# A change to a kernel

A Trainium2 kernel in Tile. Each change is traced through the code before it is run; then its result is given, and at the end why.

## The inputs

From the reference program:

~~~python
kernel_name = 'mk_prb_d1_jaxref_r4_77c99b'
_drawn_inputs = setup_inputs
def setup_inputs(seed: int=0):
    np.random.seed(seed)
    _w = jnp.asarray
    def _L0_attn_setup():
        import jax, jax.numpy as jnp
        import numpy as np
        B, N, D = (2, 512, 256)
        H, WS = (16, 128)
        DH = D // H
        HALF = WS // 2
        key = jax.random.key(seed)
        ks = jax.random.split(key, 5)
        return {'x': jax.random.normal(ks[0], (B, N, D), dtype=jnp.float32), 'Wqkv': jax.random.normal(ks[1], (D, 3 * D), dtype=jnp.float32) * 0.02, 'bqkv': jax.random.normal(ks[2], (3 * D,), dtype=jnp.float32) * 0.02, 'Wout': jax.random.normal(ks[3], (D, D), dtype=jnp.float32) * 0.02, 'bout': jax.random.normal(ks[4], (D,), dtype=jnp.float32) * 0.02}
    _L0_attn_in = _L0_attn_setup()
    def _L0_ffn_setup():
        import jax, jax.numpy as jnp
        import numpy as np
        NEG_INF = -1e+30
        def _moe_forward(x, router_w, router_b, w1, b1, w2, b2, top_k=2):
            B, S, D = x.shape
            E = router_w.shape[1]
            logits = jnp.einsum('bsd,de->bse', x, router_w) + router_b
            top_vals, top_idx = jax.lax.top_k(logits, top_k)
            keep = jax.nn.one_hot(top_idx, E, dtype=logits.dtype).sum(-2) > 0
            sparse_logits = jnp.where(keep, logits, NEG_INF)
            gating = jax.nn.softmax(sparse_logits, axis=-1)
            xf = x.reshape(-1, D)
            gf = gating.reshape(-1, E)
            h = jax.nn.relu(jnp.einsum('td,edh->eth', xf, w1) + b1[:, None, :])
            y = jnp.einsum('eth,ehd->etd', h, w2) + b2[:, None, :]
            out = jnp.einsum('etd,te->td', y, gf)
            return out.reshape(B, S, D)
        key = jax.random.key(seed)
        ks = jax.random.split(key, 5)
        B, S, D, E, H = (2, 512, 256, 8, 1024)
        scale = 0.02
        return {'x': jax.random.normal(ks[0], (B, S, D), dtype=jnp.float32), 'router_w': jax.random.normal(ks[1], (D, E), dtype=jnp.float32) * scale, 'router_b': jnp.zeros((E,), dtype=jnp.float32), 'w1': jax.random.normal(ks[2], (E, D, H), dtype=jnp.float32) * scale, 'b1': jnp.zeros((E, H), dtype=jnp.float32), 'w2': jax.random.normal(ks[3], (E, H, D), dtype=jnp.float32) * scale, 'b2': jnp.zeros((E, D), dtype=jnp.float32)}
    _L0_ffn_in = _L0_ffn_setup()
    _d = {'L0_attn_x': _L0_attn_in['x'], 'L0_attn_Wqkv': _L0_attn_in['Wqkv'], 'L0_attn_bqkv': _L0_attn_in['bqkv'], 'L0_attn_Wout': _L0_attn_in['Wout'], 'L0_attn_bout': _L0_attn_in['bout'], 'L0_ffn_router_w': _L0_ffn_in['router_w'], 'L0_ffn_router_b': _L0_ffn_in['router_b'], 'L0_ffn_w1': _L0_ffn_in['w1'], 'L0_ffn_b1': _L0_ffn_in['b1'], 'L0_ffn_w2': _L0_ffn_in['w2'], 'L0_ffn_b2': _L0_ffn_in['b2']}
    _x0 = _d['L0_attn_x']
    _d['L0_attn_x'] = jax.random.normal(jax.random.fold_in(jax.random.key(seed), 1), (8, 512, 256), dtype=_x0.dtype)
    del _x0
    return _d
def setup_inputs(seed=0):
    import zlib
    import numpy as np
    out = dict(_drawn_inputs(seed))
    spreads = {'L0_ffn_router_b': (0.0, 0.303), 'L0_ffn_b1': (0.0, 0.537), 'L0_ffn_b2': (0.0, 0.1)}
    factors = {'L0_attn_Wqkv': 6.085, 'L0_attn_bqkv': 7.665, 'L0_attn_Wout': 5.009, 'L0_attn_bout': 2.933}
    for name, (base, spread) in spreads.items():
        noise = np.random.default_rng([zlib.crc32(name.encode()), seed]).standard_normal(out[name].shape)
        drawn = base * np.exp(spread * noise) if base else spread * noise
        out[name] = jnp.asarray(drawn.astype(out[name].dtype))
    for name, factor in factors.items():
        out[name] = (out[name] * factor).astype(out[name].dtype)
    return out
~~~

## The kernel

This version passes the check below. Parts that the changes do not touch are left out, as marked.

~~~python
from contextlib import ExitStack, nullcontext
import concourse.bass as bass
import concourse.tile as tile
from concourse import mybir
from concourse.ap import dram_disjoint_views
from concourse.bass import ts
from concourse.masks import make_identity
from concourse._compat import with_exitstack
F32 = mybir.dt.float32
BF16 = mybir.dt.bfloat16
I32 = mybir.dt.int32
AF = mybir.ActivationFunctionType
ALU = mybir.AluOpType
AX = mybir.AxisListType
PSUM = bass.MemoryType.PSUM
DRAM = bass.MemoryType.DRAM
ORDER = mybir.DependencyInfo(mybir.DependencyClass.NoSync, mybir.DependencyReason.DATA)
@with_exitstack
def kernel_body(
    ctx: ExitStack,
# ... lines 21 to 32 left out
    out: bass.AP,
):
    nc = tc.nc
    B, N, D = x.shape
    E, _, HID = w1.shape
    P = 128
    NH, DH, HALF = 16, 16, 64
    KC = D // P
# ... lines 41 to 46 stand in the diff
    TILES = (TOPK * B * N + E * (TS - 1)) // TS
    SURE = TILES - 2
    THIRD = 44
    LN_EPS = 1e-5
    QSCALE = DH ** -0.5
    NEG = -1e30
    const = ctx.enter_context(tc.tile_pool(name="const", bufs=1))
    rows = ctx.enter_context(tc.tile_pool(name="rows", bufs=1))
    wpool = ctx.enter_context(tc.tile_pool(name="wpool", bufs=2))
    spool = ctx.enter_context(tc.tile_pool(name="spool", bufs=3))
# ... lines 57 to 64 stand in the diff
    dram = ctx.enter_context(tc.tile_pool(name="dram", bufs=1, space=DRAM))
    dr = ctx.enter_context(tc.tile_pool(name="dr", bufs=2, space=DRAM))
    ps_c = ctx.enter_context(tc.tile_pool(name="ps_c", bufs=2, space=PSUM))
    ps_t = ctx.enter_context(tc.tile_pool(name="ps_t", bufs=1, space=PSUM))
    ps_a = ctx.enter_context(tc.tile_pool(name="ps_a", bufs=1, space=PSUM))
    ps_m = ctx.enter_context(tc.tile_pool(name="ps_m", bufs=3, space=PSUM))
    pe_last = []
    def pe(op):
        if pe_last:
            tc.add_manual_dep(op.ins, pe_last.pop(), ORDER, reason="order of PE")
        pe_last.append(op.ins.name)
        return op
    def matmul(*args, **kwargs):
        return pe(nc.tensor.matmul(*args, **kwargs))
    def transpose(*args):
        return pe(nc.tensor.transpose(*args))
    xd = dram.tile([B * N, D], F32, tag="xd", name="xd")
    gd = dram.tile([1 + NA * TOPK * P, 1], F32, tag="gd", name="gd")
    b1d = dram.tile([E, P, HC], F32, tag="b1d", name="b1d")
    ctx.enter_context(
# ... lines 85 to 92 left out
    for b in range(B):
        if b % 2 == 0:
            pair = wpool.tile(
                [P, 2, NT, D], F32, tag=("w1", "w2")[b // 2 % 2], name=f"x_{b}"
            )
        xt[b] = pair[:, b % 2]
        nc.sync.dma_start(out=xt[b], in_=x[b].rearrange("(t p) d -> p t d", p=P))
    braw = const.tile([6, A, 32], F32, tag="braw", name="braw")
    for s in range(3):
        nc.scalar.dma_start(
            out=braw[2 * s : 2 * s + 2],
            in_=bqkv[s * D : (s + 1) * D].rearrange("(a i r) -> i a r", i=2, r=32),
        )
    rw = const.tile([P, KC, 32], F32, tag="rw", name="rw")
    nc.gpsimd.memset(rw.rearrange("p k e -> p (k e)"), 0.0)
    nc.scalar.dma_start(out=rw[:, :, 0:E], in_=router_w.rearrange("(k p) e -> p k e", p=P))
# ... lines 109 to 115 stand in the diff
    wo = const.tile([P, 2, D], F32, tag="wo", name="wo")
    bo = const.tile([P, D], F32, tag="bo", name="bo")
    def load_others():
        nc.sync.dma_start(out=b1raw, in_=b1.rearrange("e (c p) -> (e c) p", p=P))
        nc.sync.dma_start(
            out=wv, in_=wqkv[:, 2 * D : 3 * D].rearrange("(k p) m -> p k m", p=P)
        )
        for a in range(A):
            nc.sync.dma_start(
                out=wo[32 * a : 32 * a + 32],
                in_=wout[64 * a : 64 * a + 64].rearrange("(i r) m -> r i m", r=32),
            )
        nc.sync.dma_start(out=bo, in_=bout.partition_broadcast(P))
# ... lines 129 to 131 left out
    ident = const.tile([P, P], F32, tag="ident", name="ident")
    make_identity(nc, ident)
    col_i = const.tile([P, P], I32, tag="col_i", name="col_i")
    nc.gpsimd.iota(col_i, pattern=[[1, P]], base=0, channel_multiplier=0)
    cols = const.tile([P, P, 16], BF16, tag="cols", name="cols")
    one = const.tile([1, 1], F32, tag="one", name="one")
    nc.vector.memset(one, 1.0)
    nc.scalar.activation(one, one, AF.Sqrt)
    nc.scalar.copy(cols, col_i.unsqueeze(2).to_broadcast([P, P, 16]))
    num_i = const.tile([P, 2], I32, tag="num_i", name="num_i")
    nc.gpsimd.iota(num_i, pattern=[[P, 2]], base=0, channel_multiplier=1)
    place_i = const.tile([P, 1], I32, tag="place_i", name="place_i")
    nc.gpsimd.iota(place_i, pattern=[[0, 1]], base=0, channel_multiplier=1)
    desc = const.tile([P, E], F32, tag="desc", name="desc")
    for e in range(E):
        nc.gpsimd.memset(desc[:, e : e + 1], float(E - e))
    for k in range(KC):
        for s in range(2):
            nc.gpsimd.tensor_copy(
                wqk[:, k, s],
                raw[:, k, ts(s, D)].rearrange("p (a i r) -> p i a r", i=2, r=32),
# ... lines 153 to 155 left out
    after = const.tile([P, P], BF16, tag="after", name="after")
    nc.gpsimd.memset(after, -1.0)
    nc.gpsimd.affine_select(
        out=after, in_=after, pattern=[[-1, P]], compare_op=ALU.is_ge, fill=0.0,
        base=0, channel_multiplier=1,
    )
    goon = const.tile([P, E, NA], BF16, tag="goon", name="goon")
    nc.gpsimd.memset(goon.rearrange("p e n -> p (e n)"), 1.0)
# ... lines 164 to 228 stand in the diff
            nc.scalar.copy(wide_b[:, i, :], bqk[:, 2, i : i + 1].to_broadcast([P, P]))
        yield
        pm = ps_m.tile([P, 512], F32, tag="m", name="bo_")
        for i in range(2):
            matmul(pm[:, 0:D], wide_b[:, i, :], wo[:, i, :], start=(i == 0), stop=(i == 1))
        nc.vector.tensor_add(bo, bo, pm[:, 0:D])
        yield
    b1T = const.tile([P, E * HC], F32, tag="b1T", name="b1T")
    def turn_b1():
        pm = ps_m.tile([P, 512], F32, tag="m", name="b1ps")
        transpose(pm[:, 0 : E * HC], b1raw, ident[: E * HC, : E * HC])
        nc.scalar.copy(b1T, pm[:, 0 : E * HC])
# ... lines 241 to 246 left out
    hn = const.tile([P, NA * TOPK, 2], BF16, tag="hn", name="hn")
    colb = const.tile([P, (TILES + 1) // 2 * 2], BF16, tag="colb", name="colb")
    def columns():
# ... lines 250 to 252 left out
        for i in range(2):
            nc.vector.tensor_scalar(hn[:, :, i], col[:, 0 : NA * TOPK], 1.0, None, ALU.add)
        nc.vector.tensor_copy(colb, col_i[:, 0 : (TILES + 1) // 2 * 2])
    mv = const.tile([P, NA, 3], F32, tag="mv", name="mv")
    rstd = const.tile([P, NA], F32, tag="rstd", name="rstd")
    shift = const.tile([P, NA], F32, tag="shift", name="shift")
    lg = const.tile([P, NA, E], F32, tag="lg", name="lg")
    xnT, xns, turned, early = {}, {}, {}, {}
    def stats(b: int):
        for h in range(2):
            n = b * NT + 2 * h
# ... lines 264 to 267 left out
    def variances(lo: int, hi: int):
        c = slice(lo * NT, hi * NT)
        var = wk.tile([P, (hi - lo) * NT], F32, tag="var", name=f"var_{lo}")
        tmp = wk.tile([P, (hi - lo) * NT], F32, tag="tmp", name=f"tmp_{lo}")
        nc.vector.tensor_scalar(var, mv[:, c, 2], 1.0 / D, LN_EPS, ALU.mult, ALU.add)
        early[lo] = var, tmp
    def root(lo: int):
        var, tmp = early[lo]
        nc.scalar.activation(tmp, var, AF.Sqrt)
    def inverse(lo: int, hi: int):
        c = slice(lo * NT, hi * NT)
        var, tmp = early.pop(lo)
        r = rstd[:, c]
        nc.vector.reciprocal(r, tmp)
        nc.vector.tensor_mul(tmp, r, r)
        nc.vector.scalar_tensor_tensor(tmp, tmp, -0.5, var, ALU.mult, ALU.mult)
        nc.vector.scalar_tensor_tensor(r, tmp, 1.5, r, ALU.add, ALU.mult)
        nc.vector.scalar_tensor_tensor(shift[:, c], mv[:, c, 1], -1.0, r, ALU.mult, ALU.mult)
    def norm(u: int, by_dve: bool):
        b, h = u // 2, u % 2
        if h == 0:
            xns[b] = io.tile([P, NT, D], F32, tag="xn", name=f"xn_{b}")
            xnT[b] = rows.tile([P, KC, N], F32, tag=f"r{b}", name=f"xnT_{b}")
        for t in (2 * h, 2 * h + 1):
            i = b * NT + t
            if by_dve and t % 2 == 1:
                nc.vector.tensor_scalar(
                    xns[b][:, t, :], xt[b][:, t, :], rstd[:, i : i + 1], shift[:, i : i + 1],
                    ALU.mult, ALU.add,
                )
            else:
                nc.scalar.activation(
                    xns[b][:, t, :], xt[b][:, t, :], AF.Identity, bias=shift[:, i : i + 1],
                    scale=rstd[:, i : i + 1],
                )
        if h == 1:
            nc.sync.dma_start(
                out=xd[b * N : (b + 1) * N].rearrange("(t p) d -> p t d", p=P), in_=xns[b]
            )
        if u % 3 < 2:
            pm = ps_c.tile([P, 2, KC, P], F32, tag="c", name=f"xt_{u}")
        else:
            pm = ps_a.tile([P, 2, KC, P], F32, tag="av", name=f"xt_{u}")
        for n in range(2):
            for k in range(KC):
                transpose(pm[:, n, k, :], xns[b][:, 2 * h + n, ts(k, P)], ident)
        turned[u] = pm
    def keep(u: int, by_act: bool):
        b, h = u // 2, u % 2
        to = xnT[b][:, :, ts(h, 2 * P)].rearrange("p k (n q) -> p k n q", n=2)
        of = turned.pop(u).rearrange("p n k q -> p k n q")
        if by_act:
            nc.scalar.copy(to, of)
        else:
            nc.vector.tensor_copy(to, of)
    wide = {}
    early_tile = o_pool.tile([P, 2, N], F32, tag="o", name="early")
    scratch = early_tile.rearrange("p j q -> p (j q)")
    def logits(b: int):
        pm = ps_m.tile([P, 512], F32, tag="m", name=f"lg_{b}")
        for k in range(KC):
            for t in range(NT):
                matmul(
                    pm[32 * t : 32 * t + 32, 0:P], rw[:, k, :], xnT[b][:, k, ts(t, P)],
                    start=(k == 0), stop=(k == KC - 1), skip_group_check=True,
                )
        wide[b] = pm
    def keep_logits(b: int):
        pm = wide[b]
        wide[b] = scratch[:, ts(b % 2, P)]
        nc.scalar.copy(wide[b], pm[:, 0:P])
    def turn_logits(b: int):
        pm = ps_m.tile([P, 512], F32, tag="m", name=f"lt_{b}")
        transpose(pm[:, 0:P], wide.pop(b), ident)
        wide[b] = pm
    def add_bias(b: int):
        pm = wide.pop(b)
        nc.vector.tensor_add(
            lg[:, b * NT : (b + 1) * NT, :],
            pm[:, 0:P].rearrange("p (t e) -> p t e", e=32)[:, :, 0:E],
            rb.unsqueeze(1).to_broadcast([P, NT, E]),
        )
    tok = const.tile([P, TILES], I32, tag="tok", name="tok")
    dest = const.tile([P, TILES], I32, tag="dest", name="dest")
    gate = const.tile([P, TILES], I32, tag="gate", name="gate")
    eid = const.tile([P, TILES], I32, tag="eid", name="eid")
    filled = const.tile([P, 1], I32, tag="filled", name="filled")
# ... lines 355 to 362 stand in the diff
        n = (hi - lo) * NT
        full = [P, n, E]
        def over(t):
            return t.unsqueeze(2).to_broadcast(full)
        pr = wk.tile([P, n], F32, tag="small", name=f"small_{lo}")
        pri, l2 = (
            scratch[:, (2 + m) * P : (2 + m) * P + n * E].rearrange("p (n e) -> p n e", e=E)
            for m in range(2)
        )
        for k, src in enumerate((lg[:, c], l2)):
# ... lines 373 to 375 left out
            nc.vector.tensor_tensor(pri, src, over(mx), ALU.is_equal)
            yield
            nc.vector.tensor_mul(pri, pri, desc.unsqueeze(1).to_broadcast(full))
# ... lines 379 to 381 left out
            nc.vector.tensor_tensor(sel[:, k, c], pri, over(pr), ALU.is_equal)
            yield
            if k == 0:
                nc.vector.scalar_tensor_tensor(l2, sel[:, 0, c], NEG, lg[:, c], ALU.mult, ALU.add)
                yield
        nc.vector.tensor_add(
            took[:, :, c].rearrange("p e n -> p n e"), sel[:, 0, c], sel[:, 1, c]
        )
        yield
    def share_out():
        e2 = wk.tile([P, NA], F32, tag="e2", name="e2")
        nc.gpsimd.tensor_sub(e2, best[:, 1], best[:, 0])
        yield
        nc.scalar.activation(e2, e2, AF.Exp)
        nc.gpsimd.tensor_scalar(g1, e2, 1.0, None, ALU.add)
        yield
        nc.vector.reciprocal(g1, g1)
# ... lines 399 to 402 left out
    def route():
        upto = wk1.tile([P, E, NA], BF16, tag="upto", name="upto")
        nc.vector.tensor_tensor_scan(
            upto.rearrange("p e n -> p (e n)"), goon.rearrange("p e n -> p (e n)"),
            took.rearrange("p e n -> p (e n)"), 0.0, ALU.mult, ALU.add,
        )
        both = ps_t.tile([P, 2, 512], F32, tag="t", name="ranks")
        total = both[:, 0]
        matmul(total[:, 0:E], ones, upto[:, :, NA - 1], start=True, stop=True)
        rank = both[:, 1, 0 : NA * E]
# ... lines 413 to 417 left out
        for s in range(2):
            dense(1, s, by_act=True)
        for t in (2, 3):
            vals(0, t)
        size_i = wk1.tile([P, E], I32, tag="size_i", name="size_i")
        size = wk1.tile([P, E], F32, tag="size", name="size")
        end = wk1.tile([P, E], F32, tag="end", name="end")
        base = wk1.tile([P, E], F32, tag="base", name="base")
        nc.vector.tensor_scalar(size_i, total[:, 0:E], float(TS - 1), None, ALU.add)
# ... lines 427 to 430 left out
        nc.vector.tensor_tensor_scan(end, ones[:, 0:E], size, 0.0, ALU.mult, ALU.add)
        nc.vector.tensor_sub(base, end, size)
        where = scratch[:, 4 * P : 6 * P].rearrange("p (n e) -> p n e", e=E)
        nc.vector.tensor_add(where, rank, base.unsqueeze(1).to_broadcast([P, NA, E]))
        first = wk1.tile([P, 2, E], F32, tag="first", name="first")
        nc.vector.tensor_mul(sel, sel, where.unsqueeze(1).to_broadcast([P, TOPK, NA, E]))
        slot = wk1.tile([P, TOPK * NA], I32, tag="slot", name="slot")
# ... lines 438 to 440 left out
        part = wk1.tile([P, TOPK * NA], BF16, tag="part", name="part")
# ... lines 442 to 444 left out
        inv = ps_m.tile([P, 512], F32, tag="m", name="inv")
        inv = inv[:, 0 : 2 * TILES]
# ... lines 447 to 450 left out
        def one_hots(c: int):
            tl = io.tile([P, 8 * D], BF16, tag="xn", name=f"tl_{c}")
            tl = tl[:, 0 : 3 * C * 2 * W].rearrange("p (s n t) -> p s n t", s=3, n=C)
            full = [P, C, W, 2]
# ... lines 455 to 551 left out
    def destinations():
        size, ends, row, inv = (late[n] for n in ("size", "ends", "row", "inv"))
# ... lines 554 to 587 left out
    tiles = {}
# ... lines 589 to 606 left out
        tiles[i].update(tg=tg)
    def third(i: int):
        return i >= THIRD and i % 3 == 2
    def spare(b: int, name: str):
        return rows.tile([P, KC, N], F32, tag=f"r{b}", name=name).rearrange("p k n -> p (k n)")
# ... lines 612 to 615 left out
    def load_1(i: int):
# ... lines 617 to 619 left out
        if third(i):
            t1 = [spare(k, f"w1_{i}_{k}") for k in range(KC)]
            for k in range(KC):
                nc.sync.dma_start(out=t1[k], in_=from_[:, k])
        else:
            t = wpool.tile([P, KC, HID], F32, tag="w1", name=f"w1_{i}")
            nc.sync.dma_start(out=t, in_=from_)
            t1 = [t[:, k] for k in range(KC)]
        tb = spool.tile([P, HC], F32, tag="b1", name=f"b1_{i}")
        nc.sync.dma_start(out=tb, in_=b1d[bass.ds(e, 1)].rearrange("o p c -> p (o c)"))
        tiles.setdefault(i, {}).update(e=e, t1=t1, tb=tb)
    def load_2(i: int):
# ... lines 632 to 634 left out
        if third(i):
            n = N * KC // D
            s["t2"] = []
            for h in range(HC // n):
                t = spare(KC + h, f"w2_{i}_{h}").rearrange("p (c d) -> p c d", d=D)
                dma = nc.sync.dma_start(out=t, in_=from_[:, ts(h, n)])
                s["t2"] += [t[:, c] for c in range(n)]
        else:
            t = wpool.tile([P, HC, D], F32, tag="w2", name=f"w2_{i}")
            dma = nc.sync.dma_start(out=t, in_=from_)
            s["t2"] = [t[:, c] for c in range(HC)]
        loaded.append(dma.ins)
        s["td"] = spool.tile([P, D], F32, tag="b2", name=f"b2_{i}")
        nc.sync.dma_start(
            out=s["td"], in_=b2[bass.ds(e, 1)].rearrange("o d -> (o d)").partition_broadcast(P)
        )
    def turn(i: int):
        s = tiles[i]
        px = ps_m.tile([P, KC, TS], F32, tag="m", name=f"px_{i}")
        for k in range(KC):
            transpose(px[:, k, :], s["tx"][:, ts(k, P)], ident)
        s["xT"] = hid.tile([P, KC, TS], F32, tag="xT", name=f"xT_{i}")
        nc.vector.tensor_copy(s["xT"], px)
    def first_layer(i: int, part: int):
        s = tiles[i]
        if part == 0:
            s["hT"] = hid.tile([P, HC, TS], F32, tag="hT", name=f"hT_{i}")
        ph = ps_m.tile([P, HC // 2, TS], F32, tag="m", name=f"h_{i}_{part}")
        for n in range(HC // 2):
            c = part * HC // 2 + n
            for k in range(KC):
                matmul(
                    ph[:, n, :], s["t1"][k][:, ts(c, P)], s["xT"][:, k, :],
                    start=(k == 0), stop=(k == KC - 1),
# ... lines 669 to 677 stand in the diff
        for c in range(HC):
            matmul(
                py[:, 0:D], s["hT"][:, c, :], s["t2"][c],
                start=(c == 0), stop=(c == HC - 1),
            )
        b2g = hid.tile([P, D], F32, tag="b2g", name=f"b2g_{i}")
        nc.scalar.activation(b2g, s["td"], AF.Identity, scale=s["tg"])
        yo = hid.tile([P, D], F32, tag="yo", name=f"yo_{i}")
        nc.vector.scalar_tensor_tensor(yo, py[:, 0:D], s["tg"], b2g, ALU.mult, ALU.add)
        nc.gpsimd.indirect_dma_start(
# ... lines 688 to 691 left out
            compute_op=ALU.add,
        )
    def expert_pieces():
        out_ = [(1, lambda: turn(0))]
        for i in range(SURE + 1):
            if i < SURE:
                out_.append((9, lambda i=i: (
# ... lines 699 to 701 left out
            if i > 0:
                out_.append((16, lambda i=i: (
                    second_layer(i - 1), ahead(load_2, i - 1, SURE),
                )))
            if i < SURE:
                out_.append((8, lambda i=i: (
                    first_layer(i, 1), ahead(load_1, i, SURE),
                )))
        return out_
# ... lines 711 to 721 left out
            second_layer(i)
    def start_experts():
        for i in range(3):
            gather(i)
        for i in range(3):
            gather_gates(i)
    PAIRS = 2 * B
# ... lines 729 to 743 stand in the diff
        for k in steps:
            if k == KC:
                continue
            matmul(
                pm, wqk[:, k, s, i].rearrange("p a r -> p (a r)"), xnT[b][:, k, :],
                start=(k == 0), stop=(k == KC - 1),
# ... lines 750 to 922 stand in the diff
            sums[b] = io.tile([P, NT, D], F32, tag="xn", name=f"sum_{b}")
# ... lines 924 to 930 stand in the diff
        if qb == NT - 1:
            nc.gpsimd.dma_start(
                out=out[b].rearrange("(t p) d -> p t d", p=P), in_=sums[b], accum_op=ALU.add
            )
    def search(u: int):
        if u < 8 * PAIRS:
            maxima(u // 8, u % 8)
# ... lines 938 to 943 left out
    def pick(n: int):
        for _ in range(n):
            if picking and next(picking[0], True):
                picking.pop(0)
# ... lines 948 to 951 left out
    for u in range(UNITS + 3):
# ... lines 953 to 959 left out
        for n in STATS.get(u, ()):
# ... lines 961 to 965 left out
        if 0 < u <= UNITS:
            keep(u - 1, by_act=u < 7 or u in (9, 11, 13, UNITS))
# ... lines 968 to 985 left out
        if u == 11:
            picking.append(choose(0, 4))
        if u == 15:
            picking.append(choose(4, 6))
        if u >= 11:
            pick(3 if u < 15 else 4)
    dense(0, 0, by_act=True)
    pick(99)
    add_bias(B - 1)
    for _ in choose(6, B):
        pass
    for b in (6, 7):
        start_result(b)
    dense(0, 1)
    for t in (0, 1):
# ... lines 1001 to 1012 stand in the diff
        out_ = [[], []]
# ... lines 1014 to 1033 stand in the diff
    share = (size - LAST - 52) / (2 * ROUNDS - 2)
    sofar = 0
    behind = []
    for n in range(ROUNDS):
        p, r = n // 4 - 1, n % 4
# ... lines 1039 to 1073 stand in the diff
    for _, f in pieces:
        f()
    with tc.If(nc.values_load(filled[0:1, 0:1], min_val=0, max_val=TILES * TS) > SURE * TS):
        last_tiles()
_INS = [
    "L0_attn_x", "L0_attn_Wqkv", "L0_attn_bqkv", "L0_attn_Wout", "L0_attn_bout",
    "L0_ffn_router_w", "L0_ffn_router_b", "L0_ffn_w1", "L0_ffn_b1", "L0_ffn_w2", "L0_ffn_b2",
]
_OUTS = [((8, 512, 256), "float32")]
def kernel(**inputs):
# ... lines 1084 to 1090 left out
    for name in _INS:
        a = _np.ascontiguousarray(inputs[name])
        arrays[f"in_{name}_dram"] = a
        args.append(
            nc.dram_tensor(
                f"in_{name}_dram", a.shape, _mybir.dt.from_np(a.dtype), kind="ExternalInput"
            ).ap()
        )
    for i, (shape, dtype) in enumerate(_OUTS):
        dt = _mybir.dt.from_np(_np.dtype(dtype))
        args.append(nc.dram_tensor(f"out_{i}_dram", shape, dt, kind="ExternalOutput").ap())
# ... lines 1102 to 1104 left out
    got = tuple(r.results[0][f"out_{i}_dram"] for i in range(len(_OUTS)))
    return got[0]
~~~

## The check

Each version is built for the chip and then run in the instruction-level simulator with its race detector on. The run must end, and the outputs must be finite and agree with the reference within bounds. A version can fail by a data race, a semaphore race, a deadlock, NaN or inf, wrong values, a read of memory that it has not written, or a refusal by the build. The simulator fills memory that was never written with NaN and refuses most reads of bytes that still belong to an earlier tile. Tile gives a tile its slot at its first write; tiles of one tag take their slots in the order in which the code first writes them, while other ready work may be reordered; a deadlock over slots is found when the kernel is built.

## Change 1, to the kernel above

~~~diff
--- before.py
+++ after.py
@@ -41,6 +41,7 @@
     NT = N // P
     NA = B * NT
     HC = HID // P
+    BK, NB = 64, N // 64
     A, G = 4, 4
     TOPK = 2
     TS = 128
@@ -57,8 +58,8 @@
     wk1 = ctx.enter_context(tc.tile_pool(name="wk1", bufs=1))
     wk = ctx.enter_context(tc.tile_pool(name="wk", bufs=2))
     p_pool = ctx.enter_context(tc.tile_pool(name="p_pool", bufs=3))
-    qk_pool = ctx.enter_context(tc.tile_pool(name="qk_pool", bufs=3))
-    o_pool = ctx.enter_context(tc.tile_pool(name="o_pool", bufs=4))
+    qk_pool = ctx.enter_context(tc.tile_pool(name="qk_pool", bufs=2))
+    o_pool = ctx.enter_context(tc.tile_pool(name="o_pool", bufs=6))
     gate_pool = ctx.enter_context(tc.tile_pool(name="gate_pool", bufs=6))
     io = ctx.enter_context(tc.tile_pool(name="io", bufs=3))
     hid = ctx.enter_context(tc.tile_pool(name="hid", bufs=2))
@@ -109,7 +110,7 @@
     rb = const.tile([P, E], F32, tag="rb", name="rb")
     nc.scalar.dma_start(out=rb, in_=router_b.partition_broadcast(P))
     wqk = const.tile([P, KC, 2, 2, A, 32], F32, tag="wqk", name="wqk")
-    raw = p_pool.tile([P, KC, 2 * D], F32, tag="p", name="raw")
+    raw = o_pool.tile([P, KC, 2 * D], F32, tag="o", name="raw")
     nc.scalar.dma_start(out=raw, in_=wqkv[:, 0 : 2 * D].rearrange("(k p) m -> p k m", p=P))
     wv = const.tile([P, KC, D], F32, tag="wv", name="wv")
     b1raw = const.tile([E * HC, P], F32, tag="b1raw", name="b1raw")
@@ -164,65 +165,46 @@
     nc.gpsimd.memset(goon[:, :, 0:1], 0.0)
     zero = const.tile([1, 1], F32, tag="zero", name="zero")
     nc.gpsimd.memset(zero, 0.0)
-    mask = const.tile([P, 2 * P], F32, tag="mask", name="mask")
+    mask = const.tile([P, 3 * BK], F32, tag="mask", name="mask")
     nc.gpsimd.memset(mask, 0.0)
-    nc.gpsimd.affine_select(
-        out=mask, in_=mask, pattern=[[1, 2 * P]], compare_op=ALU.is_ge, fill=NEG,
-        base=0, channel_multiplier=-1,
-    )
-    nc.gpsimd.affine_select(
-        out=mask, in_=mask, pattern=[[-1, 2 * P]], compare_op=ALU.is_ge, fill=NEG,
-        base=2 * HALF, channel_multiplier=1,
-    )
+    for j in range(2):
+        m = mask[ts(j, BK)]
+        nc.gpsimd.affine_select(
+            out=m, in_=m, pattern=[[1, 3 * BK]], compare_op=ALU.is_ge, fill=NEG,
+            base=0, channel_multiplier=-1,
+        )
+        nc.gpsimd.affine_select(
+            out=m, in_=m, pattern=[[-1, 3 * BK]], compare_op=ALU.is_ge, fill=NEG,
+            base=2 * HALF, channel_multiplier=1,
+        )
     nc.sync.dma_start(out=gd[0:1], in_=zero)
-    vA, nms = [], []
-    bc = wk1.tile([P, 2, N], F32, tag="bc", name="bc")
+    vA = []
+    most = [wk1.tile([P, 2, 2, A, NB // 2], F32, tag=f"nm{n}", name=f"nm{n}") for n in range(2)]
+    bc = wk1.tile([P, N], F32, tag="bc", name="bc")
     def clear():
         for i in range(2):
-            t = wk1.tile([P, NT, NH // 2, 2, 32], F32, tag=f"vA{i}", name=f"vA{i}")
-            nc.gpsimd.memset(t.rearrange("p t h j c -> p (t h j c)"), 0.0)
-            nc.gpsimd.memset(t[:, :, :, 0, DH : DH + 1], 1.0)
-            nc.gpsimd.memset(t[:, :, :, 1, 0:1], 1.0)
+            t = wk1.tile([P, NB, NH // 2, 32], F32, tag=f"vA{i}", name=f"vA{i}")
+            nc.gpsimd.memset(t.rearrange("p t h c -> p (t h c)"), 0.0)
             vA.append(t)
-        for n in range(2):
-            t = wk1.tile([P, NT, A, 32], F32, tag=f"nm{n}", name=f"nm{n}")
-            nc.gpsimd.memset(t.rearrange("p t a r -> p (t a r)"), 0.0)
-            nms.append(t)
-        nc.gpsimd.memset(bc.rearrange("p j q -> p (j q)"), 0.0)
-    ROW = [DH, 0]
     place = const.tile([P, 1], F32, tag="place", name="place")
     at = const.tile([P, 2], F32, tag="at", name="at")
     qat = const.tile([P, 2], F32, tag="qat", name="qat")
-    hot = const.tile([P, 2], F32, tag="hot", name="hot")
     bqk = const.tile([P, 3, 2], F32, tag="bqk", name="bqk")
-    kb_ = const.tile([P, 2, 2], F32, tag="kb", name="kb")
     qb_ = const.tile([P, 2, 2], F32, tag="qb", name="qb")
     def places():
         nc.vector.tensor_scalar(place_i, place_i, 31, None, ALU.bitwise_and)
         nc.vector.tensor_copy(place, place_i)
         for j, op in enumerate((ALU.is_lt, ALU.is_ge)):
             nc.vector.tensor_scalar(at[:, j : j + 1], place, float(DH), None, op)
-            nc.vector.tensor_scalar(hot[:, j : j + 1], place, float(ROW[j]), None, ALU.is_equal)
         nc.vector.tensor_scalar(qat, at, QSCALE, None, ALU.mult)
-    choice = const.tile([P, 2, P], F32, tag="choice", name="choice")
-    def choices():
-        nc.vector.memset(choice.rearrange("p j m -> p (j m)"), 0.0)
-        for j in range(2):
-            for a in range(A):
-                nc.vector.tensor_copy(
-                    choice[32 * a : 32 * a + 32, j, 32 * a : 32 * a + 32],
-                    hot[32 * a : 32 * a + 32, j : j + 1].to_broadcast([32, 32]),
-                )
     def qk_bias():
         bps = ps_m.tile([P, 512], F32, tag="m", name="bps")
         transpose(bps[:, 0:6], braw.rearrange("q a r -> q (a r)"), ident[:6, :6])
         nc.scalar.copy(bqk.rearrange("p s i -> p (s i)"), bps[:, 0:6])
         full = [P, 2, 2]
-        for to, s, by in ((kb_, 1, at), (qb_, 0, qat)):
-            nc.vector.tensor_mul(
-                to, bqk[:, s].unsqueeze(2).to_broadcast(full), by.unsqueeze(1).to_broadcast(full)
-            )
-        nc.vector.tensor_add(kb_, kb_, hot.unsqueeze(1).to_broadcast(full))
+        nc.vector.tensor_mul(
+            qb_, bqk[:, 0].unsqueeze(2).to_broadcast(full), qat.unsqueeze(1).to_broadcast(full)
+        )
     def out_bias():
         wide_b = wk1.tile([P, 2, P], F32, tag="bv", name="bv")
         for i in range(2):
@@ -355,8 +337,7 @@
     gates = const.tile([P, TOPK, NA], F32, tag="gates", name="gates")
     best = const.tile([P, TOPK, NA], F32, tag="best", name="best")
     g1, g2 = gates[:, 0], gates[:, 1]
-    sel = p_pool.tile([P, 2, TOPK, NA, E], F32, tag="p", name="sel")
-    sel = sel[:, 0]
+    sel = p_pool.tile([P, TOPK, NA, E], F32, tag="p", name="sel")
     took = wk1.tile([P, E, NA], BF16, tag="took", name="took")
     def choose(lo: int, hi: int):
         c = slice(lo * NT, hi * NT)
@@ -669,9 +650,14 @@
                 )
         for n in range(HC // 2):
             c = part * HC // 2 + n
-            nc.scalar.activation(
-                s["hT"][:, c, :], ph[:, n, :], AF.Relu, bias=s["tb"][:, c : c + 1]
-            )
+            if part == 0:
+                nc.scalar.activation(
+                    s["hT"][:, c, :], ph[:, n, :], AF.Relu, bias=s["tb"][:, c : c + 1]
+                )
+            else:
+                nc.vector.tensor_scalar(
+                    s["hT"][:, c, :], ph[:, n, :], s["tb"][:, c : c + 1], 0.0, ALU.add, ALU.max
+                )
     def second_layer(i: int):
         s = tiles.pop(i)
         py = ps_m.tile([P, 512], F32, tag="m", name=f"y_{i}")
@@ -729,15 +715,16 @@
     qk = {}
     outs = {}
     def reach(t: int):
-        lo, hi = max(0, t * P - HALF), min(N, (t + 1) * P + HALF)
-        return lo, hi, lo - (t * P - HALF)
+        lo, hi = max(0, (t - 1) * BK), min(N, (t + 2) * BK)
+        return lo, hi, lo - (t - 1) * BK
     opening = {}
     def dense(p: int, s: int, by_act: bool = False, steps=range(KC + 1)):
         b, i = p // 2, p % 2
-        if s == 0 and 0 in steps:
-            qk[p] = tuple(
-                qk_pool.tile([P, 2, N], F32, tag=n, name=f"{n}_{p}") for n in ("q", "k")
-            )
+        if 0 in steps:
+            if s == 0:
+                qk[p, 0] = qk_pool.tile([P, NB, 2, BK], F32, tag="q", name=f"q_{p}")
+            else:
+                qk[p, 1] = qk_pool.tile([P, N], F32, tag="k", name=f"k_{p}")
         if 0 in steps:
             opening[p, s] = ps_m.tile([P, N], F32, tag="m", name=f"qk_{p}_{s}")
         pm = opening[p, s]
@@ -750,173 +737,201 @@
             )
         if KC not in steps:
             return
+        if s == 1:
+            nc.scalar.activation(qk[p, 1], pm, AF.Identity, bias=bqk[:, 1, i : i + 1])
+            return
         for j in range(2):
-            to = qk[p][s][:, j, :]
-            if s == 1:
+            to = qk[p, 0][:, :, j, :]
+            of = pm.rearrange("p (n q) -> p n q", q=BK)
+            if by_act:
                 nc.scalar.activation(
-                    to, pm, AF.Identity, bias=kb_[:, i, j : j + 1], scale=at[:, j : j + 1]
-                )
-            elif by_act:
-                nc.scalar.activation(
-                    to, pm, AF.Identity, bias=qb_[:, i, j : j + 1], scale=qat[:, j : j + 1]
+                    to, of, AF.Identity, bias=qb_[:, i, j : j + 1], scale=qat[:, j : j + 1]
                 )
             else:
                 nc.vector.tensor_scalar(
-                    to, pm, bqk[:, 0, i : i + 1], qat[:, j : j + 1], ALU.add, ALU.mult
-                )
+                    to, of, bqk[:, 0, i : i + 1], qat[:, j : j + 1], ALU.add, ALU.mult
+                )
+    keyed = {}
+    def other_way(p: int, step: int):
+        if step == 0:
+            q = qk_pool.tile([P, N], F32, tag="qf", name=f"qf_{p}")
+            k = qk_pool.tile([P, NB, 2, BK], F32, tag="kh", name=f"kh_{p}")
+            keyed[p] = q, k
+            of = qk[p, 0]
+            nc.vector.tensor_add(
+                q.rearrange("p (n q) -> p n q", q=BK), of[:, :, 0, :], of[:, :, 1, :]
+            )
+        else:
+            j = step - 1
+            nc.scalar.activation(
+                keyed[p][1][:, :, j, :], qk[p, 1].rearrange("p (n q) -> p n q", q=BK),
+                AF.Identity, scale=at[:, j : j + 1],
+            )
     def vals(b: int, t: int):
         pm = ps_m.tile([P, 512], F32, tag="m", name=f"v_{b}_{t}")
-        for k in range(KC):
-            matmul(
-                pm[:, 0:D], xnT[b][:, k, ts(t, P)], wv[:, k, :],
-                start=(k == 0), stop=(k == KC - 1),
-            )
-        to = vA[b % 2][:, t].rearrange("p h j c -> p h (j c)").rearrange(
-            "p h (u d) -> p h u d", d=DH
-        )[:, :, 0:4:3, :]
-        nc.scalar.copy(to, pm[:, 0:D].rearrange("p (h j d) -> p h j d", j=2, d=DH))
-    first = [(h, j, ah) for h in range(2) for j in range(2) for ah in range(2)]
-    second = [(j, h, ah) for j in range(2) for h in range(2) for ah in range(2)]
+        for n in range(2):
+            for k in range(KC):
+                for j in range(2):
+                    matmul(
+                        pm[ts(j, BK), ts(n, P)], xnT[b][:, k, ts(2 * t + n, BK)],
+                        wv[:, k, :].rearrange("p (h j d) -> p h j d", j=2, d=DH)[:, :, j, :],
+                        start=(k == 0), stop=(k == KC - 1), skip_group_check=True,
+                    )
+        for j in range(2):
+            to = vA[b % 2][ts(j, BK), ts(t, 2), :, ts(j, DH)]
+            of = pm[ts(j, BK), 0 : 2 * P].rearrange("p (n h d) -> p n h d", n=2, d=DH)
+            if j == 0:
+                nc.scalar.copy(to, of)
+            else:
+                nc.vector.tensor_copy(to, of)
+    pending = []
     def maxima(p: int, n: int):
-        half, j, ah = first[n]
-        q, k = qk[p]
+        t, ah = n // 2, n % 2
+        q, k = qk[p, 0], qk[p, 1]
         sc = []
         for c in range(2):
-            sc.append(ps_c.tile([P, 2, 2 * P], F32, tag="c", name=f"sc_{p}_{n}_{c}"))
+            sc.append(ps_c.tile([P, 512], F32, tag="c", name=f"sc_{p}_{n}_{c}"))
+            sc[c] = sc[c][:, 0 : 6 * BK].rearrange("p (i k) -> p i k", i=2)
         for i in range(2):
-            qb = 2 * half + i
+            qb = 2 * t + i
             lo, hi, off = reach(qb)
             for c in range(2):
                 r = 32 * (2 * ah + c)
                 matmul(
-                    sc[c][:, i, 0 : hi - lo], q[r : r + 32, j, ts(qb, P)],
-                    k[r : r + 32, j, lo:hi], start=True, stop=True,
-                )
+                    sc[c][:, i, off : off + hi - lo],
+                    q[r : r + 32, qb].rearrange("r j q -> r (j q)"),
+                    k[r : r + 32, lo:hi], start=True, stop=True,
+                )
+        less = wk.tile([P, 2, 2, 3 * BK], F32, tag="less", name=f"less_{p}_{n}")
         for c in range(2):
             for i in range(2):
-                qb = 2 * half + i
+                qb = 2 * t + i
                 lo, hi, off = reach(qb)
-                junk = wk.tile([P, 2 * P], BF16, tag="junk", name=f"jk_{p}_{n}_{c}_{i}")
                 nc.vector.tensor_tensor_reduce(
-                    out=junk[:, 0 : hi - lo],
-                    in0=sc[c][:, i, 0 : hi - lo],
+                    out=less[:, c, i, off : off + hi - lo],
+                    in0=sc[c][:, i, off : off + hi - lo],
                     in1=mask[:, off : off + hi - lo],
                     scale=-1.0,
                     scalar=3.0e38,
                     op0=ALU.add,
                     op1=ALU.min,
-                    accum_out=nms[p % 2][:, qb, 2 * ah + c, ROW[j] : ROW[j] + 1],
-                )
+                    accum_out=most[p % 2][:, qb // 4, 0, 2 * ah + c, qb % 4 : qb % 4 + 1],
+                )
+        pending.append((p, n, less))
+    def add_up():
+        while pending:
+            p, n, less = pending.pop(0)
+            t, ah = n // 2, n % 2
+            for c in range(2):
+                for i in range(2):
+                    qb = 2 * t + i
+                    lo, hi, off = reach(qb)
+                    both = most[p % 2][:, qb // 4, :, 2 * ah + c, qb % 4 : qb % 4 + 1]
+                    one = less[:, c, i, off : off + hi - lo]
+                    nc.scalar.activation(
+                        one, one, AF.Exp, bias=both[:, 0], scale=-1.0, accum_out=both[:, 1]
+                    )
+    memory, spread = {}, {}
+    def invert(p: int, half: int):
+        s = most[p % 2][:, half, 1].rearrange("p a n -> p (a n)")
+        nc.vector.reciprocal(s, s)
     def put_maxima(p: int, half: int):
-        pm = ps_m.tile([P, 2 * P], F32, tag="m", name=f"nt_{p}_{half}")
-        for i in range(2):
-            transpose(
-                pm[:, ts(i, P)],
-                nms[p % 2][:, 2 * half + i].rearrange("p a r -> p (a r)"), ident,
-            )
+        if half == 0:
+            memory[p] = dr.tile([2, 2, 2, A, N // 2], F32, tag="d", name=f"d_{p}")
+        pm = ps_m.tile([P, 512], F32, tag="m", name=f"nt_{p}_{half}")
+        transpose(
+            pm[0:32, 0:P], most[p % 2][:, half].rearrange("p k a n -> p (k a n)"), ident
+        )
+        t = wk1.tile([32, P], F32, tag="nt", name=f"nt_{p}_{half}")
+        nc.vector.tensor_copy(t, pm[0:32, 0:P])
+        for kind in range(2):
+            nc.sync.dma_start(
+                out=memory[p][half, kind].rearrange("j a (n q) -> (a n) j q", q=BK),
+                in_=t[ts(kind, 16)].rearrange("r (j q) -> r j q", j=2),
+            )
+    def spread_maxima(p: int, half: int):
+        t = spread[p, half] = o_pool.tile([P, A, N // 2], F32, tag="o", name=f"mx_{p}_{half}")
         for j in range(2):
-            to = qk[p][0][:, j, ts(half, 2 * P)]
-            nc.vector.scalar_tensor_tensor(
-                to, pm, at[:, 1 - j : 2 - j], to, ALU.mult, ALU.add
-            )
+            nc.sync.dma_start(
+                out=t[ts(j, BK)].rearrange("p a q -> p (a q)"),
+                in_=memory[p][half, 0, j].rearrange("a q -> (a q)").partition_broadcast(BK),
+            )
+    def spread_inverses(p: int):
+        d = memory.pop(p)
+        for a in range(A):
+            for j in range(2):
+                r = 32 * a + DH * j
+                nc.sync.dma_start(
+                    out=bc[r : r + DH].rearrange("p (h q) -> p h q", h=2),
+                    in_=d[:, 1, j, a].partition_broadcast(DH),
+                )
     weights = {}
     def weigh(p: int, n: int):
-        j, half, ah = second[n]
-        q, k = qk[p]
-        st = ps_t.tile([P, 2, 2, 2 * P], F32, tag="t", name=f"st_{p}_{n}")
+        t, ah = n // 2, n % 2
+        q, k = keyed[p]
+        st = ps_t.tile([P, 2, 512], F32, tag="t", name=f"st_{p}_{n}")
+        st = st[:, :, 0 : 6 * BK].rearrange("p c (i q) -> p c i q", i=2)
+        w = weights[p, n] = p_pool.tile([P, 2, 2, 3 * BK], F32, tag="p", name=f"p_{p}_{n}")
         for i in range(2):
-            kb = 2 * half + i
+            kb = 2 * t + i
             lo, hi, off = reach(kb)
             for c in range(2):
                 r = 32 * (2 * ah + c)
                 matmul(
-                    st[:, c, i, off : off + hi - lo], k[r : r + 32, j, ts(kb, P)],
-                    q[r : r + 32, j, lo:hi], start=True, stop=True,
-                )
-        w = weights[p, n] = p_pool.tile([P, 2, 2, 2 * P], F32, tag="p", name=f"p_{p}_{n}")
-        cut = slice(HALF, 4 * P) if half == 0 else slice(0, 4 * P - HALF)
-        nc.scalar.activation(
-            w.rearrange("k c i q -> k c (i q)")[:, :, cut],
-            st.rearrange("k c i q -> k c (i q)")[:, :, cut],
-            AF.Exp,
-        )
+                    st[:, c, i, off : off + hi - lo],
+                    k[r : r + 32, kb].rearrange("r j q -> r (j q)"),
+                    q[r : r + 32, lo:hi], start=True, stop=True,
+                )
+        H = N // 2
         for i in range(2):
-            lo, hi, off = reach(2 * half + i)
-            end = off + hi - lo
-            one = w[:, :, i, off:P]
+            kb = 2 * t + i
+            lo, hi, off = reach(kb)
+            for half in range(2):
+                a, z = max(lo, half * H), min(hi, (half + 1) * H)
+                if a < z:
+                    o = slice(off + a - lo, off + z - lo)
+                    nc.vector.tensor_add(
+                        w[:, :, i, o], st[:, :, i, o],
+                        spread[p, half][:, ts(ah, 2), a - half * H : z - half * H],
+                    )
+        cut = slice(BK if t == 0 else 0, 6 * BK - (BK if t == NB // 2 - 1 else 0))
+        flat = w.rearrange("k c i q -> k c (i q)")[:, :, cut]
+        nc.scalar.activation(flat, flat, AF.Exp)
+        for j in range(2):
+            front = w[ts(j, BK), :, 1 if t == 0 else 0 :, 0:BK]
             nc.gpsimd.affine_select(
-                out=one, in_=one, pattern=[[0, 2], [1, P - off]], compare_op=ALU.is_ge,
-                fill=0.0, base=off, channel_multiplier=-1,
-            )
-            two = w[:, :, i, P:end]
+                out=front, in_=front, pattern=[[0, 2], [0, front.shape[2]], [1, BK]],
+                compare_op=ALU.is_ge, fill=0.0, base=0, channel_multiplier=-1,
+            )
+            back = w[ts(j, BK), :, 0 : 1 if t == NB // 2 - 1 else 2, 2 * BK : 3 * BK]
             nc.gpsimd.affine_select(
-                out=two, in_=two, pattern=[[0, 2], [-1, end - P]], compare_op=ALU.is_ge,
-                fill=0.0, base=0, channel_multiplier=1,
+                out=back, in_=back, pattern=[[0, 2], [0, back.shape[2]], [-1, BK]],
+                compare_op=ALU.is_ge, fill=0.0, base=0, channel_multiplier=1,
             )
     av = {}
     def values(p: int, n: int):
-        j, half, ah = second[n]
+        t, ah = n // 2, n % 2
         b, pair = p // 2, p % 2
-        if half == 0 and ah == 0:
-            av[p, j] = ps_a.tile([P, N], F32, tag="av", name=f"av_{p}_{j}")
+        if n == 0:
+            av[p] = ps_a.tile([P, N], F32, tag="av", name=f"av_{p}")
         w = weights.pop((p, n))
         for i in range(2):
-            kb = 2 * half + i
+            kb = 2 * t + i
             lo, hi, off = reach(kb)
             for c in range(2):
                 a = 2 * ah + c
                 matmul(
-                    av[p, j][32 * a : 32 * a + 32, lo:hi],
-                    vA[b % 2][:, kb, 2 * a + pair, j, :],
+                    av[p][32 * a : 32 * a + 32, lo:hi],
+                    vA[b % 2][:, kb, 2 * a + pair, :],
                     w[:, c, i, off : off + hi - lo],
                     start=(kb == 0),
-                    stop=(kb == NT - 1),
+                    stop=(kb == NB - 1),
                     skip_group_check=True,
                 )
-        if half == 1 and ah == 1:
-            if j == 0:
-                outs[p] = o_pool.tile([P, 2, N], F32, tag="o", name=f"o_{p}")
-            nc.scalar.copy(outs[p][:, j, :], av.pop((p, j)))
-    parts = {}
-    def put_sums(p: int):
-        d1 = dr.tile([A, 2, N], F32, tag="d1", name=f"d1_{p}")
-        for j in range(2):
-            r = DH * (1 - j)
-            nc.sync.dma_start(out=d1[:, j], in_=outs[p][r : P : 32, j, :])
-        parts[p] = d1
-    def gather_sums(p: int):
-        rs = wk.tile([P, A * 2 * N // P], F32, tag="rs", name=f"rs_{p}")
-        nc.sync.dma_start(out=rs, in_=parts[p].rearrange("a j (s r) -> (a j s) r", r=32))
-        parts[p] = rs
-    def invert(p: int):
-        nc.vector.reciprocal(parts[p], parts[p])
-    def put_inverses(p: int):
-        d2 = dr.tile([A, 2, N], F32, tag="d2", name=f"d2_{p}")
-        nc.sync.dma_start(out=d2.rearrange("a j (s r) -> (a j s) r", r=32), in_=parts[p])
-        parts[p] = d2
-    def spread_inverses(p: int):
-        d2 = parts.pop(p)
-        for a in range(A):
-            for j in range(2):
-                r = 32 * a + DH * j
-                nc.sync.dma_start(
-                    out=bc[r : r + DH, j, :], in_=d2[a, j].partition_broadcast(DH)
-                )
-    def scale(p: int):
-        o = outs[p]
-        nc.vector.tensor_mul(o, o, bc)
-        nc.vector.tensor_add(o[:, 0, :], o[:, 0, :], o[:, 1, :])
-    def scale_at_once(p: int, j: int):
-        o = outs[p]
-        pm = ps_m.tile([P, N], F32, tag="m", name=f"den_{p}_{j}")
-        matmul(pm, choice[:, j, :], o[:, j, :], start=True, stop=True)
-        inv = bc[:, j, :]
-        nc.vector.reciprocal(inv, pm)
-        nc.vector.scalar_tensor_tensor(
-            o[:, j, :], o[:, j, :], at[:, j : j + 1], inv, ALU.mult, ALU.mult
-        )
-        if j == 1:
-            nc.vector.tensor_add(o[:, 0, :], o[:, 0, :], o[:, 1, :])
+        if n == 7:
+            if pair == 0:
+                outs[b] = o_pool.tile([P, 2, N], F32, tag="o", name=f"o_{b}")
+            nc.vector.tensor_mul(outs[b][:, pair, :], av.pop(p), bc)
     sums = {}
     def project(b: int, qb: int):
         if qb == 0:
@@ -924,7 +939,7 @@
         po = ps_m.tile([P, 512], F32, tag="m", name=f"po_{b}_{qb}")
         for i in range(2):
             matmul(
-                po[:, 0:D], outs[2 * b + i][:, 0, ts(qb, P)], wo[:, i, :],
+                po[:, 0:D], outs[b][:, i, ts(qb, P)], wo[:, i, :],
                 start=(i == 0), stop=(i == 1),
             )
         nc.vector.tensor_add(sums[b][:, qb, :], po[:, 0:D], bo)
@@ -1001,12 +1016,12 @@
         vals(0, t)
     route()
     start_experts()
-    search(0)
-    dense(2, 0, by_act=True)
+    for u in range(3):
+        search(u)
+        add_up()
     pieces = expert_pieces()
     pieces.pop(0)[1]()
     ROUNDS = 4 * (PAIRS + 1) + 1
-    divide = {1: gather_sums, 2: invert, 3: put_inverses, 4: spread_inverses, 6: scale}
     LAST = 66
     bias = out_bias()
     def others(p: int, r: int):
@@ -1014,20 +1029,33 @@
         if p == -1 and r == 1:
             out_[0].append((0, lambda: next(bias)))
             out_[1].append((4, lambda: next(bias)))
-        if p == -1 and r == 2:
-            out_[0].append((0, choices))
         if p == -1 and r == 0:
             out_[0].append((0, free_rows))
             out_[1].append((2, destinations))
-        if 0 <= p < PAIRS - 2 and r < 2 and (p, r) != (0, 0):
+        if 0 <= p < PAIRS - 2 and r < 2:
             out_[r % 2].append((8, lambda: dense(p + 2, r)))
         if 2 <= p < PAIRS - 2 and r in (1, 2):
             out_[r % 2].append((4, lambda: vals(p // 2 + 1, 2 * (p % 2) + r - 1)))
-        if 1 < p < PAIRS and p % 2 == 1:
-            if r >= 2:
-                for h in range(2):
-                    out_[h].append((4, lambda h=h: project(p // 2 - 1, 2 * r - 4 + h)))
+        if 1 < p < PAIRS and p % 2 == 0 and r >= 2:
+            for h in range(2):
+                qb = 2 * (r - 2) + h
+                out_[h].append((4, lambda qb=qb: project(p // 2 - 1, qb)))
         return out_
+    def between(m: int):
+        for p in range(PAIRS):
+            for half in range(2):
+                step = m - 8 * p - 4 * half
+                if step == 1:
+                    invert(p, half)
+                if step == 2:
+                    put_maxima(p, half)
+                if step == 4:
+                    spread_maxima(p, half)
+            step = m - 8 * p
+            if 5 <= step < 8:
+                other_way(p, step - 5)
+            if step == 12:
+                spread_inverses(p)
     work = [others(n // 4 - 1, n % 4) for n in range(ROUNDS)]
     size = sum(c for c, _ in pieces)
     size += sum(c for w in work for h in w for c, _ in h)
@@ -1039,35 +1067,25 @@
         for part in range(2 if n < ROUNDS - 1 else 1):
             if 0 <= p < PAIRS:
                 weigh(p, 2 * r + part)
-            search(2 * n + part + 1)
+            search(2 * n + part + 3)
             if part == 0:
-                ended = [pv for pv, nv in behind if nv == 7]
                 for pv, nv in behind:
                     values(pv, nv)
                 behind = [(p, 2 * r), (p, 2 * r + 1)] if 0 <= p < PAIRS else []
-                for pv in ended:
-                    if pv < PAIRS - 1:
-                        put_sums(pv)
             for c, f in work[n][part]:
                 f()
                 sofar += c
+            add_up()
+            between(2 * n + part)
             if n == ROUNDS - 1:
                 break
-            step = divide.get(2 * r + part)
-            if p > 0 and step:
-                step(p - 1)
             while pieces and sofar + pieces[0][0] / 2 < (2 * n + part + 1) * share:
                 c, f = pieces.pop(0)
                 f()
                 sofar += c
-            if part == 0 and r % 2 == 1 and p + 1 < PAIRS:
-                put_maxima(p + 1, r // 2)
     def until(left: int):
         while sum(c for c, _ in pieces) > left:
             pieces.pop(0)[1]()
-    for j, left in enumerate((LAST + 44, LAST + 26)):
-        until(left)
-        scale_at_once(PAIRS - 1, j)
     until(LAST)
     for qb in range(NT):
         project(B - 1, qb)
~~~

### Trace

**1. Hunks in order.**
- Constants BK=64 and NB=8. qk_pool goes 3→2 bufs, o_pool 4→6.
- `raw` moves from tag "p" to tag "o".
- `mask` becomes [P,192], built per 64-partition half. `nms` becomes `most` [P,2,2,4,4]. `bc` becomes [P,512] with no memset. `vA` becomes [P,8,8,32]. `hot`, `kb_` and `choice` go.
- `sel` loses its padding.
- `first_layer` part 1 applies Relu on VectorE.
- `dense`, `other_way`, `vals`, `maxima`, `add_up`, `invert`, `put_maxima`, `spread_*`, `weigh` and `values` use 64-row blocks with two heads stacked in partitions.
- `project` reads `outs[b]`. The opening, `others`, `between` and the main loop are rescheduled, and `scale_at_once` goes.

**2. Mask.** Block t has its window start at (t-1)*64 and its query at 64t+p. The allowed key column is p..p+128. The selects keep col-p>=0 and 128+p-col>=0, per half. Correct for both halves.

**3. Scores.** `q` is [P,8,2,64] and is zeroed by `qat` outside head j. `k` is unmasked with its bias. The lhsT `q[r:r+32, qb]` flattens to 128 columns, so output partitions are (j,q). For t=0, lo=0, hi=128, off=64. For t=7, lo=384, hi=512, off=0, width 128. Each `sc[c]` is one bank and takes one row tile only, r=64ah+32c, so the row-tile rule for a shared bank is not touched. The next tile in the slot waits for the reducing reads.

**4. Sums.** `less` = -(score+mask), and its minimum is -max. `Exp` with scale -1 and bias -max gives exp(score-max), and masked entries become exp(-1e30)=0. The written column range equals the read one. Could `most` be transposed half unwritten, now that its memset is gone? Half 0 covers qb 0..3, n=0..3, all four a, kinds 0 and 1: 32 columns. `put_maxima(p,h)` runs at m=8p+4h+2. By then searches up to u=m+3 and their `add_up` are issued, beyond the needed 8p+4h+3. Every column is written.

**5. DRAM trip.** The transposed rows are (kind a n) and the columns (j q). The destination "(a n) j q" has a stride 256 and n stride 64 with n=4, so it merges. `spread_maxima` puts head j's row on partitions 64j..64j+63, matching `st` partitions (j,key). `spread_inverses` fills r=32a+16j, 16 rows each: 8*16=128 partitions, both halves of 256. So `bc` is complete before its read. It is written at m=8p+12 and read by `values(p,7)` at m=8p+16. The last pair p=15 gives m=132 and 136, and the loop's last m is 136. The `d` tile is in use from 8p+2 to 8p+12. A DRAM read after a DRAM write through separate DMAs is tracked on the tile, so the queue order is not relied on.

**6. Weigh.** `kh` is masked by `at` per j, `qf` is the sum of the two masked parts; `other_way` runs at m=8p+5..7 and `weigh(p,0)` at 8p+8. kb=0,1 reach at most q=192, so only half 0 is read. kb=3 reaches 320 and needs `spread[p,1]`, issued at 8p+8, while that weigh is at 8p+10. Present.
Cuts: t=0 gives 64..384, t=3 gives 0..320 (192+128), both exactly the written columns. The front select keeps x>=key and the back keeps x<=key. The skipped blocks are i=0 front at t=0 and i=1 back at t=3, which are never written. Entries outside the window take Exp before they are zeroed. Scores have a spread near 4, so the exponent stays far below overflow.
The added `tensor_add` has one PSUM input (`st`) and one SBUF input, which is legal.

**7. Values.** `vA` rows of head j hold data in columns 16j..16j+15 and zero elsewhere from `clear()`, so the [128,32] lhsT yields both heads in rows 32a..32a+31. `start` only at kb=0 clears the bank in quadrant a. Columns 128..191 at kb=1 then overwrite, and 0..127 accumulate. Correct. `outs[b][:, pair]` agrees with `wo[:, i]`.

**8. `vals`.** Output is pm[64j.., 128n..], K=128. The two j outputs lie in different quadrants, so the interleaved k groups do not clear each other. n=1's start comes after n=0 is complete, and it clears bits, not data. Does the moving operand's shape fit? It is [P,8,16] with step 32 against a flat [64,128] output: 128 elements each. The encoding takes such a pattern, but whether the builder accepts unequal ranks is not shown, and the Trainium skill does not say. ScalarE and VectorE evacuate different quadrants. The b=1 calls stand in left-out lines.

**9. Slots.** q_P is written at m=8P-8; q_{P-2} was last read at 8P-11. k_P is at 8P-5, against 8P-9. kh_p is at 8p+6, against 8p-1. Tag "o": mx(p,0) lives 8p+4..8p+13, mx(p,1) 8p+8..8p+15, o_b 16b+16..16b+31. That is at most four or so of six, and `early` and `raw` are used before. Tag "p" needs three: two behind, one new. PE order places each maximum's transpose before the weigh that depends on it, so no cycle.

**10. Schedule.** dense(P,0) comes at 8P-8, dense(P,1) at 8P-5, maxima(P,0) at 8P-3. project(b) comes at 16b+28..31, after pair 2b+1 ended at 16b+24. vA[0] is rewritten at m=27, after its last read at m=24. Each is in order.

**11. Space.** Bytes per partition: o +8192; p -3072; `less` +6144; junk and rs -1280; nms to `most` -3584; bc -2048; choice -1024; mask -256; nt +512. qk and vA are unchanged (24576 and 16384). Net is +3584. The visible tiles come to roughly 205 KiB or less, of about 208, and several tiles are left out, so the total cannot be formed. An open risk.

**12. `first_layer`.** (ph+tb) max 0 is Relu, and the [P,1] scalar is legal. PSUM remains 2+2+1+3=8 banks.

**13. Weighing.** No wrong value, unwritten read or slot cycle appears. What remains is a build refusal, from space or from the strided moving operand in `vals`. The riskiest new access is `weigh` reading `spread[p, half]`, closed by `if step == 4: spread_maxima(p, half)` together with `if a < z:`. A pass is the forecast.

Verdict before the run: it passes the check (chance of passing: 71 in 100).

### Result

The version passed the check. It also gave the right result on a Trainium2 chip.

## Why change 1 passed

A near version deadlocked:

~~~text
DeadlockException: Deadlock detected!
Tile q_2_956 (needed by I-960, InstActivation from kernel.py::747) is waiting for a slot of tag 'q' of pool 'qk_pool' (bufs=2); all of that tag's slots are held by q_0_591, q_1_648.
Tile w1_2_1069 (needed by I-1070, InstDMACopy from kernel.py::607) is waiting for a slot of tag 'w1' of pool 'wpool' (bufs=2); all of that tag's slots are held by w1_0_747, w1_1_841.
Tile less_0_3_1003 (needed by I-1004, InstCustomDveAnt from kernel.py::810) is waiting for a slot of tag 'less' of pool 'wk' (bufs=2); all of that tag's slots are held by less_0_1_968, less_0_2_983.
[cut]
~~~

From that version to this one:

~~~diff
--- before.py
+++ after.py
@@ -1020,6 +1020,4 @@
         search(u)
         add_up()
-        if u == 0:
-            dense(2, 0, by_act=True)
     pieces = expert_pieces()
     pieces.pop(0)[1]()
@@ -1035,5 +1033,5 @@
             out_[0].append((0, free_rows))
             out_[1].append((2, destinations))
-        if 0 <= p < PAIRS - 2 and r < 2 and (p, r) != (0, 0):
+        if 0 <= p < PAIRS - 2 and r < 2:
             out_[r % 2].append((8, lambda: dense(p + 2, r)))
         if 2 <= p < PAIRS - 2 and r in (1, 2):
~~~

The easiest place to break was the `q` ring, cut by `qk_pool ... bufs=2` while `q_0` is still being read. Its last readers are `maxima(0, 7)`, at m=4, and `other_way(0, 0)`, at m=5. With `if 0 <= p < PAIRS - 2 and r < 2:`, `dense(2, 0)` is issued at m=8, after both, so `q_2` finds a released slot.

The near version instead called `dense(2, 0, by_act=True)` after `search(0)`, ahead of `maxima(0, 1)` to `maxima(0, 7)` and `other_way(0, 0)`. Its message shows that wait: `q_2_956`, needed by an `InstActivation`, with both slots held by `q_0_591` and `q_1_648`.

The `less` line fits the other half of the cycle. `less_0_1` and `less_0_2` are freed by the Exp calls of `add_up`, likely kept behind the blocked ScalarE activation. `maxima(0, 3)` then gets no slot, so the readers of `q_0` do not finish. The message does not name that ScalarE link and is cut; the `w1` line is likely a consequence.

The deciding rule is that, when all of its tag's slots are held, a tile waits for a slot until one holder's uses finish, so the uses of at least one holder must not depend on work kept behind the waiting write. It comes from the slot rule stated with the check and from the message.

The trace in hindsight. Step 9 decided it: q_P is written at 8P-8 against a last read at 8P-11, which for P=2 is m=8 against m=5. It covered the loop, gave the opening no check of its own, and did not count the two `less` slots; its "so no cycle" looked at PE order only. Step 11's listed items sum to +3584, which leaves out the few bytes freed by `hot` and `kb_`, and its "roughly 205 KiB" was an estimate over left-out tiles. Step 6's "spread near 4" was a guess, and step 8 left the `b=1` calls to unprinted lines. The pass settles space and the strided moving operand in `vals` for the build and simulator. The stated correct chip result supports them on trn2.

To carry over. When a change cuts a pool's `bufs` or issues a producer early, list every remaining reader of the tile whose slot it takes. Check that each is issued before the new write, and that none needs work queued behind that write on its engine.
